# A change to a kernel

A Trainium2 kernel in Tile for eight cores. Each change is traced through the code before it is run; then its result is given, and at the end why.

## The inputs

From the reference program:

~~~python
kernel_name = 'mk_adj_preln_d1_adj_128_044989'
_drawn_inputs = setup_float32
def setup_float32(seed: int = 0):
    np.random.seed(seed)
    _w = jnp.asarray
    def _rec_inputs():
        import jax
        import jax.numpy as jnp
        _gk = jax.random.key(0)
        x = -0.003407 + 1.001 * jax.random.normal(jax.random.fold_in(_gk, 1), (3327, 128), jnp.float32)
        _a = jax.random.bernoulli(jax.random.fold_in(_gk, 2), 0.00240457, (3327, 3327))
        _a = jnp.logical_or(_a, jnp.swapaxes(_a, -1, -2))
        _a = jnp.logical_or(_a, jnp.eye(3327, dtype=bool))
        _af = _a.astype(jnp.float32)
        _af = _af * jax.random.uniform(jax.random.fold_in(_gk, 3), (3327, 3327), jnp.float32, 0.05, 5.06092)
        adj = _af
        return x, adj
    x, adj = _rec_inputs()
    def _L0_gnn_setup():
        import jax, jax.numpy as jnp
        import numpy as np
        N = 1024
        D = 128
        H = 8
        key = jax.random.key(0)
        ks = jax.random.split(key, 7)
        s = (D * H) ** (-0.5)
        return {'x': jax.random.normal(ks[0], (N, D), dtype=jnp.float32), 'spatial_encoding': jax.random.normal(ks[1], (N, N), dtype=jnp.float32), 'edge_encoding': jax.random.normal(ks[2], (N, N), dtype=jnp.float32), 'Wq': jax.random.normal(ks[3], (D * H, D), dtype=jnp.float32) * s, 'Wk': jax.random.normal(ks[4], (D * H, D), dtype=jnp.float32) * s, 'Wv': jax.random.normal(ks[5], (D * H, D), dtype=jnp.float32) * s, 'Wo': jax.random.normal(ks[6], (D, D * H), dtype=jnp.float32) * s}
    _L0_gnn_all = _L0_gnn_setup()
    _L0_gnn_in = {k: v for k, v in _L0_gnn_all.items() if k in ('Wq', 'Wk', 'Wv', 'Wo', )}
    del _L0_gnn_all
    return {
        "x": x,
        "adj": adj,
        "L0_gnn_Wq": _L0_gnn_in["Wq"],
        "L0_gnn_Wk": _L0_gnn_in["Wk"],
        "L0_gnn_Wv": _L0_gnn_in["Wv"],
        "L0_gnn_Wo": _L0_gnn_in["Wo"],
    }
def setup_float32(seed=0):
    import zlib
    import numpy as np
    out = dict(_drawn_inputs(seed))
    spreads = {}
    factors = {'L0_gnn_Wq': 8.0, 'L0_gnn_Wk': 8.0}
    for name, (base, spread) in spreads.items():
        noise = np.random.default_rng([zlib.crc32(name.encode()), seed]).standard_normal(out[name].shape)
        drawn = base * np.exp(spread * noise) if base else spread * noise
        out[name] = jnp.asarray(drawn.astype(out[name].dtype))
    for name, factor in factors.items():
        out[name] = (out[name] * factor).astype(out[name].dtype)
    return out
def setup_inputs():
    return {k: jnp.asarray(v).astype(jnp.bfloat16) for k, v in setup_float32(0).items()}
~~~

## The kernel

This version passes the check below. Lines that stand in the diff are not repeated here, as marked.

~~~python
import concourse.bass as bass
import concourse.tile as tile
from concourse import mybir
BF = mybir.dt.bfloat16
F32 = mybir.dt.float32
ACTF = mybir.ActivationFunctionType
ALU = mybir.AluOpType
AX = mybir.AxisListType
N = 3327
NP = 3328
D = 128
NB = 26
GN = 4
NQ = NP // GN
J = NQ // 104
CH = 416
# ... lines 17 to 26 stand in the diff
def kernel(tc, ins, outs):
    nc = tc.nc
    x, adj = ins["x"], ins["adj"]
    Wq, Wk, Wv, Wo = (ins["L0_gnn_W" + c] for c in "qkvo")
    out = outs[0]
    def geo(eng):
        pid = eng.partition_id()
        return pid // 4, pid % 4
# ... lines 35 to 199 stand in the diff
                nc.scalar.activation(E[:, 9 * g:9 * g + nb, j * 104:(j + 1) * 104],
# ... lines 201 to 219 stand in the diff
                for m0 in range(0, NB, 3):
                    nm = min(3, NB - m0)
                    for g0 in range(0, 4 * nm, 3):
                        groups.append((q, c, m0, nm, g0, min(3, 4 * nm - g0)))
        osbs = {}
        def finish_unit(q, c, avp):
            avs = wp.tile([128, CH], F32, name="avs")
            nc.vector.tensor_copy(avs[:], avp[:])
            yield "pe"
            pt = misc_tile([104, 4, 128], F32)
            for s in range(2):
                nc.tensor.transpose(pt[:, s, :], avs[:, s * 104:(s + 1) * 104], identf[:])
            yield "pe"
            for s in range(2, 4):
                nc.tensor.transpose(pt[:, s, :], avs[:, s * 104:(s + 1) * 104], identf[:])
            yield "dve"
            osb = osbs[q]
            pv = pt[:].rearrange("p s (a c) -> p s a c", a=4)
            rec = wp.tile([104, 4, 4, 1], F32, name="rec")
            nc.vector.reciprocal(rec[:], pv[:, :, :, 8:9])
            nc.vector.tensor_tensor(rec[:], rec[:],
                                    qmask[:, 4 * c:4 * c + 4].unsqueeze(2).unsqueeze(3).broadcast_to([104, 4, 4, 1]),
                                    ALU.mult)
            nc.vector.tensor_tensor(osb[:, :, 4 * c:4 * c + 4, :].rearrange("p a j c -> p j a c"),
                                    pv[:, :, :, 0:8], rec[:].broadcast_to([104, 4, 4, 8]), ALU.mult)
            if c == NCH - 1:
                nc.gpsimd.dma_start(heads_view(oflat, hg_g * 512 + 4 * q * HS + ng_g * (NQ * 8), NQ, 104),
# ... lines 247 to 253 stand in the diff
                pt = misc_tile([128, 1024], BF)
                for t in range(8):
                    nc.tensor.transpose(pt[:, t * 128:(t + 1) * 128], O[:, t * 128:(t + 1) * 128], identb[:])
                nc.vector.tensor_copy(OT[:], pt[:].rearrange("p (t r) -> p t r", t=8))
            else:
                nc.sync.dma_start_transpose(OT[:], src)
            yield "wait"
            yield "pe"
            py = misc_tile([128, 128], F32)
            for t in range(8):
                nc.tensor.matmul(py[:], OT[:, t, :], WTo[:, t, :], start=(t == 0), stop=(t == 7))
                if t == 3:
                    yield "pe"
# ... lines 267 to 280 stand in the diff
        lane = deque()
        lane2 = deque()
        state = {"cur": None, "need": None, "ready": 0, "cur2": None, "ready2": 0}
        def run_one(i, pe_ok):
            if state["cur"] is None:
# ... lines 286 to 300 stand in the diff
                    return
                state["cur2"] = lane2.popleft()
            if i < state["ready2"]:
                return
            try:
                next(state["cur2"])
# ... lines 307 to 387 stand in the diff
        with tc.collective(replica_groups=[list(range(8))], shared_outs=[every[:]], sems=1) as cc:
            (recv,) = cc.sems
            cc.remote_dma_broadcast_einops(every[:], ysend[:].rearrange("p k d -> p (k d)"),
                                           remote_sem=recv, repeat="R p f -> S p R f")
            cc.wait_inc(recv, 16, acquire=[every[:]])
        ev = every[:].rearrange("p r (k d) -> p r k d", d=128)
        fin = fp.tile([128, 2, RT, 128], BF, name="fin")
        edge = fp.tile([1, 4, 128], BF, name="edge")
        nc.sync.dma_start(edge[:], ev[127:128, 0:4, RT - 1, :])
        for hg in range(2):
            xr = xs if hg == 0 else fp.tile([128, RT, D], BF, name="xr1")
            r0 = 1663 * hg
            xr = fp.tile([128, RT, D], BF, name="xr%d" % hg)
            nc.sync.dma_start(xr[:], x[r0:r0 + RT * 128, :].rearrange("(t p) d -> p t d", p=128))
            acc = fp.tile([128, RT, 128], F32, name="acc%d" % hg)
            nc.vector.tensor_tensor(acc[:], xr[:], ev[:, 4 * hg, :, :], ALU.add)
            for r in range(1, 4):
                nc.vector.tensor_tensor(acc[:], acc[:], ev[:, 4 * hg + r, :, :], ALU.add)
            if hg == 1:
                for r in range(4):
                    nc.vector.tensor_tensor(acc[0:1, 0, :], acc[0:1, 0, :], edge[:, r, :], ALU.add)
            nc.vector.tensor_copy(fin[:, hg], acc[:])
        nc.sync.dma_start(out[0:1536, :].rearrange("(t p) d -> p t d", p=128), fin[:, 0, 0:12, :])
        nc.sync.dma_start(out[1536:1663, :], fin[0:127, 0, 12, :])
        nc.sync.dma_start(out[1663:3327, :].rearrange("(t p) d -> p t d", p=128), fin[:, 1])
~~~

## The check

Each version is built for the chip and then run in the instruction-level simulator with its race detector on. The run must end, and the outputs must be finite and agree with the reference within bounds. A version can fail by a data race, a semaphore race, a deadlock, NaN or inf, wrong values, a read of memory that it has not written, or a refusal by the build. The simulator fills memory that was never written with NaN and refuses most reads of bytes that still belong to an earlier tile. Tile gives a tile its slot at its first write; tiles of one tag take their slots in the order in which the code first writes them, while other ready work may be reordered; a deadlock over slots is found when the kernel is built.

## Change 1, to the kernel above

~~~diff
--- before.py
+++ after.py
@@ -17,10 +17,10 @@
 NCH = NQ // CH
 HL = 64
 NQUAD = HL // 4
-SEGS = [(0, 1), (0, 2), (1, 4), (3, 7), (6, 13)]
-SEG_OF = [0, 1, 2, 2] + [3] * 4 + [4] * 8
 RT = 13
 HS = N * 8
+TILE = 131072
+SEGS = [(4 * q * HS // TILE, min(RT, (4 * (q + 1) * HS + 519) // TILE + 1)) for q in range(NQUAD)]
 SCALE = 128.0 ** -0.5
 def input_shard_spec():
     return {}
@@ -35,165 +35,179 @@
     hg_s, ng_s = geo(nc.sync)
     hg_g, ng_g = geo(nc.gpsimd)
     from contextlib import ExitStack
+    PE, ACT, DVE = mybir.EngineType.PE, mybir.EngineType.Activation, mybir.EngineType.DVE
     with ExitStack() as st0:
         st = st0.enter_context(ExitStack())
         cp = st0.enter_context(tc.sbuf_pool(name="const", bufs=1))
         dp = st0.enter_context(tc.tile_pool(name="dram", bufs=1, space=bass.MemoryType.DRAM))
         ps = st.enter_context(tc.psum_pool(name="ps", bufs=1))
         wp = st.enter_context(tc.sbuf_pool(name="work", bufs=2))
-        adjp = st.enter_context(tc.sbuf_pool(name="adjp", bufs=2))
         ap_ = st.enter_context(tc.sbuf_pool(name="apool", bufs=3))
+        adjp = st.enter_context(tc.sbuf_pool(name="adjp", bufs=5))
+        st.enter_context(tc.manual_schedule(
+            engines={PE, ACT, DVE, mybir.EngineType.Pool, mybir.EngineType.SP}))
         def sc_tile(shape, dt):
             return ps.tile(shape, dt, tag="sc", bufs=2, name="sc")
         def misc_tile(shape, dt):
             return ps.tile(shape, dt, tag="misc", bufs=1, name="misc")
+        def a_tile():
+            return ap_.tile([128, 12, CH], BF, tag="A", name="A")
+        seg = [{c: dp.tile([(t1 - t0) * TILE + 40960], BF, name="seg%d%s" % (i, c)) for c in "qkv"}
+               for i, (t0, t1) in enumerate(SEGS)]
+        oflat = dp.tile([(RT + 1) * TILE], BF, name="oflat")
+        mtab = dp.tile([4, 104 * J], F32, name="mtab")
+        xs = cp.tile([128, RT, D], BF, name="xs")
+        xsrc = x[bass.ds(hg_s * 1663, RT * 128), :].rearrange("(t p) d -> p t d", p=128)
+        wts = {}
+        def load_w(c, w):
+            wn = wp.tile([128, 8, D], BF, name="wn", bufs=4)
+            nc.sync.dma_start(wn[:], w[:, :].rearrange("(t p) d -> p t d", p=128))
+            wts[c] = wn
+        def load_adj(j, an, pad=True):
+            r0 = ng_s * NQ + j
+            if j < J - 1:
+                nc.sync.dma_start(an[0:104, 0:N], adj[bass.ds(r0, 104, 8), :])
+            else:
+                nc.sync.dma_start(an[0:96, 0:N], adj[bass.ds(r0, 96, 8), :])
+                nc.sync.dma_start(an[96:103, 0:N], adj[bass.ds(r0 + 96 * 8, 7, 8), :])
+                nc.sync.dma_start(an[103:104, 0:N], adj[bass.ds((ng_s * 3327 + 2) // 4 + 831, 1), :])
+            if pad:
+                nc.gpsimd.memset(an[0:104, N:NP], -30000.0)
+            return an
+        def ad_tile(shape):
+            return adjp.tile(shape, BF, tag="ad", name="ad")
+        nc.sync.dma_start(xs[:, 0:2, :], xsrc[:, 0:2, :])
+        load_w("k", Wk)
+        load_w("q", Wq)
         identb = cp.tile([128, 128], BF, name="identb")
         identf = cp.tile([128, 128], F32, name="identf")
         nc.gpsimd.memset(identf[:], 0.0)
         nc.gpsimd.affine_select(out=identf[:], in_=identf[:], compare_op=ALU.not_equal, fill=1.0,
                                 base=0, pattern=[[-1, 128]], channel_multiplier=1)
-        nc.vector.tensor_copy(identb[:], identf[:])
         eps = cp.tile([128, 1], F32, name="eps")
         nc.vector.memset(eps[:], 1e-5)
-        zt = cp.tile([128, 1024], BF, name="zt")
-        nc.vector.memset(zt[:], 0.0)
-        seg = [{c: dp.tile([(t1 - t0 + 1) * 131072], BF, name="seg%d%s" % (i, c)) for c in "qkv"}
-               for i, (t0, t1) in enumerate(SEGS)]
-        oflat = dp.tile([(RT + 1) * 131072], BF, name="oflat")
-        mtab = dp.tile([4, 104 * J], F32, name="mtab")
-        xs = cp.tile([128, RT, D], BF, name="xs")
-        xsrc = x[bass.ds(hg_s * 1663, RT * 128), :].rearrange("(t p) d -> p t d", p=128)
-        nc.sync.dma_start(xs[:, 0:1, :], xsrc[:, 0:1, :])
-        wts = {}
-        for c, w in (("k", Wk), ("q", Wq), ("v", Wv)):
-            wn = wp.tile([128, 8, D], BF, name="wn", bufs=4)
-            nc.sync.dma_start(wn[:], w[:, :].rearrange("(t p) d -> p t d", p=128))
-            wts[c] = wn
-        nc.sync.dma_start(xs[:, 1:, :], xsrc[:, 1:, :])
-        wo_n = wp.tile([128, 8, 128], BF, name="wn", bufs=4)
-        nc.sync.dma_start(wo_n[:], Wo[:, :].rearrange("p (t k) -> p t k", t=8))
-        for c in "qkv":
-            for i, (t0, t1) in enumerate(SEGS):
-                nc.gpsimd.dma_start(seg[i][c][(t1 - t0) * 131072:].rearrange("(p f) -> p f", p=128), zt[:])
-        for t in range(RT + 1):
-            nc.gpsimd.dma_start(oflat[t * 131072:(t + 1) * 131072].rearrange("(p f) -> p f", p=128), zt[:])
-        mones = cp.tile([4, 104 * J], F32, name="mones")
-        nc.vector.memset(mones[:], 1.0)
-        mw = nc.gpsimd.dma_start(mtab[:, :], mones[:])
-        mzero = cp.tile([1, 1], F32, name="mzero")
-        nc.vector.memset(mzero[:], 0.0)
-        nc.gpsimd.dma_start(mtab[3:4, 104 * J - 1:104 * J], mzero[:])
-        qmask = cp.tile([104, J], F32, name="qmask")
-        nc.sync.dma_start(qmask[:], mtab[bass.ds(ng_s, 1), :].rearrange("o (p j) -> (o p) j", j=J))
+        nc.vector.tensor_copy(identb[:], identf[:])
+        an_pro = [a_tile()[:].rearrange("p a b -> p (a b)") for j in range(3)] + [ad_tile([112, NP])]
+        load_adj(0, an_pro[0])
+        Kp = cp.tile([128, NB, 4, 32], BF, name="Kp")
+        Qp = cp.tile([112, J, 4, 32], BF, name="Qp")
+        Vp = [cp.tile([128, NB, 4, 32], BF, name="Vp%d" % i) for i in range(2)]
+        nc.gpsimd.memset(Kp[:], 0.0)
+        nc.gpsimd.memset(Qp[:], 0.0)
+        nc.gpsimd.memset(Vp[0][:], 0.0)
+        nc.gpsimd.memset(Vp[0][:, :, :, 8:9], 1.0)
+        mv = cp.tile([128, RT, 2], F32, name="mv")
+        rstd = cp.tile([128, RT, 1], F32, name="rstd")
+        hT = cp.tile([128, RT * 128], BF, name="hT")
+        def ln_stat(t):
+            s6 = wp.tile([128, 6], F32, name="s6")
+            nc.vector.bn_stats(s6[:], xs[:, t, :])
+            nc.vector.bn_aggr(mv[:, t, :], s6[:])
+        def ln_rstd(t0, t1):
+            sd = wp.tile([128, RT, 1], F32, name="sd")
+            nc.scalar.activation(sd[:, t0:t1, :], mv[:, t0:t1, 1:2], ACTF.Ln, bias=eps[:])
+            nc.scalar.activation(rstd[:, t0:t1, :], sd[:, t0:t1, :], ACTF.Exp, scale=-0.5)
+        def ln_apply(t, h):
+            nc.vector.tensor_scalar(h, xs[:, t, :], mv[:, t, 0:1], rstd[:, t, :], ALU.subtract, ALU.mult)
         WT = {}
-        for c in ("k", "q", "v"):
+        def prep_w(c):
             pt = sc_tile([128, 1024], BF)
             for t in range(8):
                 nc.tensor.transpose(pt[:, t * 128:(t + 1) * 128], wts[c][:, t, :], identb[:])
             WT[c] = cp.tile([128, 1024], BF, name="WT" + c)
             nc.vector.tensor_copy(WT[c][:], pt[:])
-        def prep_wo():
-            pt = misc_tile([128, 1024], BF)
-            for t in range(8):
-                nc.tensor.transpose(pt[:, t * 128:(t + 1) * 128], wo_n[:, t, :], identb[:])
-            w = cp.tile([128, 8, 128], BF, name="WTo")
-            nc.vector.tensor_copy(w[:], pt[:].rearrange("p (t d) -> p t d", t=8))
-            return w
-        mv = cp.tile([128, RT, 2], F32, name="mv")
-        rstd = cp.tile([128, RT, 1], F32, name="rstd")
-        hT = cp.tile([128, RT * 128], BF, name="hT")
-        def ln_stats(t0, t1):
-            for t in range(t0, t1):
-                s6 = wp.tile([128, 6], F32, name="s6")
-                nc.vector.bn_stats(s6[:], xs[:, t, :])
-                nc.vector.bn_aggr(mv[:, t, :], s6[:])
-            sd = wp.tile([128, RT, 1], F32, name="sd")
-            nc.scalar.activation(sd[:, t0:t1, :], mv[:, t0:t1, 1:2], ACTF.Sqrt, bias=eps[:])
-            nc.vector.reciprocal(rstd[:, t0:t1, :], sd[:, t0:t1, :])
-        def ln_apply(t):
-            h = wp.tile([128, D], BF, name="h")
-            nc.vector.tensor_scalar(h[:], xs[:, t, :], mv[:, t, 0:1], rstd[:, t, :], ALU.subtract, ALU.mult)
-            return h
-        def store_rows(t, c, sb):
+        def store_rows(t, c, sb, which):
             for i, (t0, t1) in enumerate(SEGS):
-                if t0 <= t < t1:
-                    nc.sync.dma_start(seg[i][c][(t - t0) * 131072:(t - t0 + 1) * 131072]
+                if t0 <= t < t1 and i in which:
+                    nc.sync.dma_start(seg[i][c][(t - t0) * TILE:(t - t0 + 1) * TILE]
                                       .rearrange("(p f) -> p f", p=128), sb[:])
-        def project(t, c, pool_tile, copy):
-            sb = wp.tile([128, 1024], BF, name="pj", bufs=4)
+        qk2 = {c: cp.tile([128, 128, 1], F32, name="max2" + c) for c in "qk"}
+        for c in "qk":
+            nc.gpsimd.memset(qk2[c][:], 0.0)
+        def norms(c, sb):
+            n2 = wp.tile([128, 128, 1], F32, name="n2")
             for u in range(2):
-                pp = pool_tile([128, 512], F32)
+                sq = wp.tile([128, 64, 8], F32, name="sq", bufs=1)
+                v = sb[:, u * 512:(u + 1) * 512].rearrange("p (n c) -> p n c", c=8)
+                nc.gpsimd.tensor_tensor(sq[:], v, v, ALU.mult)
+                for w in (4, 2):
+                    nc.gpsimd.tensor_tensor(sq[:, :, 0:w], sq[:, :, 0:w], sq[:, :, w:2 * w], ALU.add)
+                nc.gpsimd.tensor_tensor(n2[:, u * 64:(u + 1) * 64, :], sq[:, :, 0:1], sq[:, :, 1:2], ALU.add)
+            return lambda: nc.vector.tensor_tensor(qk2[c][:], qk2[c][:], n2[:], ALU.max)
+        def project(t, c):
+            sb = wp.tile([128, 1024], BF, name="pj", bufs=3)
+            for u in range(2):
+                pp = misc_tile([128, 512], F32)
                 nc.tensor.matmul(pp[:], hT[:, t * 128:(t + 1) * 128], WT[c][:, u * 512:(u + 1) * 512],
                                  start=True, stop=True)
                 yield "dve"
-                copy(sb[:, u * 512:(u + 1) * 512], pp[:])
+                nc.vector.tensor_copy(sb[:, u * 512:(u + 1) * 512], pp[:])
                 if u == 0:
                     yield "pe"
-            store_rows(t, c, sb)
-        ln_stats(0, 1)
-        h0 = ln_apply(0)
-        pt0 = sc_tile([128, 128], BF)
-        nc.tensor.transpose(pt0[:], h0[:], identb[:])
-        nc.vector.tensor_scalar_max(hT[:, 0:128], pt0[:], 0.0)
-        for c in "kqv":
-            for _ in project(0, c, sc_tile, nc.any.tensor_copy):
-                pass
-        ln_stats(1, RT)
-        Kp = cp.tile([128, NB, 4, 32], BF, name="Kp")
-        Qp = cp.tile([112, J, 4, 32], BF, name="Qp")
-        Vp = [cp.tile([128, NB, 4, 32], BF, name="Vp%d" % i) for i in range(2)]
-        for tl in [Kp, Qp] + Vp:
-            nc.gpsimd.memset(tl[:], 0.0)
-        for tl in Vp:
-            nc.gpsimd.memset(tl[:, :, :, 8:9], 1.0)
+            store_rows(t, c, sb, range(NQUAD))
+            proj_done.add((t, c))
+            if c in "qk":
+                upd = norms(c, sb)
+                yield "wait"
+                upd()
+        proj_done = set((0, c) for c in "kqv")
+        def project0(c):
+            sb = wp.tile([128, 1024], BF, name="pj", bufs=3)
+            for u in range(2):
+                pp = sc_tile([128, 512], F32)
+                nc.tensor.matmul(pp[:], hT[:, 0:128], WT[c][:, u * 512:(u + 1) * 512], start=True, stop=True)
+                (nc.vector.tensor_copy if u == 0 else nc.scalar.copy)(sb[:, u * 512:(u + 1) * 512], pp[:])
+            store_rows(0, c, sb, [0])
+            return sb
         def heads_view(t, base, rows, parts):
             return (t[bass.ds(base, 4 * HS)].rearrange("(a r) -> a r", a=4)[:, 0:rows * 8]
                     .rearrange("a (p f) -> p a f", p=parts))
+        class Prep:
+            def __init__(self, q):
+                self.q = q
+                self.base = hg_s * 512 + (4 * q * HS - SEGS[q][0] * TILE)
+                self.KT = wp.tile([128, NB, 128], BF, name="KT")
+                self.QT = wp.tile([128, J, 112], BF, name="QT")
+                self.kn = wp.tile([128, 4, 208], BF, name="kn")
+                self.vn = wp.tile([128, 4, 208], BF, name="vn")
+                self.qn = wp.tile([104, 4, J * 8], BF, name="qn")
+                self.vp = Vp[q % 2]
+            def load_kv(self, c, dst):
+                for a in range(4):
+                    nc.sync.dma_start(dst[:, a, :], seg[self.q][c][bass.ds(self.base + a * HS, NP * 8)]
+                                      .rearrange("(p f) -> p f", p=128))
+            def load_k(self):
+                self.load_kv("k", self.kn)
+            def load_q(self):
+                nc.sync.dma_start(self.qn[:], heads_view(seg[self.q]["q"], self.base + ng_s * (NQ * 8), NQ, 104))
+            def load_v(self):
+                self.load_kv("v", self.vn)
+            def pads(self):
+                nc.gpsimd.tensor_copy(Kp[:, :, :, 0:8], self.kn[:].rearrange("p a (b c) -> p b a c", c=8))
+                nc.gpsimd.tensor_copy(Qp[0:104, :, :, 0:8], self.qn[:].rearrange("p a (b c) -> p b a c", c=8))
+            def transposes(self):
+                nc.sync.dma_start_transpose(self.KT[:], Kp[:].rearrange("p b a c -> p (b a c)"))
+                nc.sync.dma_start_transpose(self.QT[:], Qp[:].rearrange("p b a c -> p (b a c)"))
+            def pad_v(self):
+                nc.gpsimd.tensor_copy(self.vp[:, :, :, 0:8], self.vn[:].rearrange("p a (b c) -> p b a c", c=8))
         def quad_prep(q):
-            sgi = SEG_OF[q]
-            src = seg[sgi]
-            base_s = hg_s * 512 + (4 * q * HS - SEGS[sgi][0] * 131072)
-            KT = wp.tile([128, NB, 128], BF, name="KT")
-            QT = wp.tile([128, J, 112], BF, name="QT")
-            kn = wp.tile([128, 4, 208], BF, name="kn")
-            vn = wp.tile([128, 4, 208], BF, name="vn")
-            qn = wp.tile([104, 4, J * 8], BF, name="qn")
-            for a in range(4):
-                nc.sync.dma_start(kn[:, a, :], src["k"][bass.ds(base_s + a * HS, NP * 8)].rearrange("(p f) -> p f", p=128))
-            nc.sync.dma_start(qn[:], heads_view(src["q"], base_s + ng_s * (NQ * 8), NQ, 104))
-            for a in range(4):
-                nc.sync.dma_start(vn[:, a, :], src["v"][bass.ds(base_s + a * HS, NP * 8)].rearrange("(p f) -> p f", p=128))
-            vp = Vp[q % 2]
-            nc.gpsimd.tensor_copy(Kp[:, :, :, 0:8], kn[:].rearrange("p a (b c) -> p b a c", c=8))
-            nc.gpsimd.tensor_copy(Qp[0:104, :, :, 0:8], qn[:].rearrange("p a (b c) -> p b a c", c=8))
-            nc.sync.dma_start_transpose(KT[:], Kp[:].rearrange("p b a c -> p (b a c)"))
-            nc.sync.dma_start_transpose(QT[:], Qp[:].rearrange("p b a c -> p (b a c)"))
-            nc.gpsimd.tensor_copy(vp[:, :, :, 0:8], vn[:].rearrange("p a (b c) -> p b a c", c=8))
-            return KT, QT, vp
+            p = Prep(q)
+            p.load_k()
+            p.load_q()
+            p.load_v()
+            p.pads()
+            p.transposes()
+            p.pad_v()
+            return p.KT, p.QT, p.vp
         E = cp.tile([128, NB, NQ], BF, name="E")
-        def load_adj(j):
-            an = adjp.tile([104, NP], BF, name="an", bufs=2)
-            r0 = ng_s * NQ + j
-            if j < J - 1:
-                nc.sync.dma_start(an[:, 0:N], adj[bass.ds(r0, 104, 8), :])
-            else:
-                nc.sync.dma_start(an[0:96, 0:N], adj[bass.ds(r0, 96, 8), :])
-                nc.sync.dma_start(an[96:103, 0:N], adj[bass.ds(r0 + 96 * 8, 7, 8), :])
-                nc.sync.dma_start(an[103:104, 0:N], adj[bass.ds((ng_s * 3327 + 2) // 4 + 831, 1), :])
-            nc.gpsimd.memset(an[:, N:NP], -30000.0)
-            return an
-        prepped = quad_prep(0)
-        for j in range(4):
-            an = load_adj(j)
-            anp = adjp.tile([104, NB, 128], BF, name="anp", bufs=2)
-            src = an[:].rearrange("p (m b) -> p b m", b=NB)
-            if j % 2 == 0:
-                nc.vector.tensor_copy(anp[:], src)
-            else:
-                nc.scalar.copy(anp[:], src)
+        def early_perm(j):
+            anp = ad_tile([112, NB, 128])
+            nc.vector.tensor_copy(anp[0:104], an_pro[j][0:104, 0:NP].rearrange("p (m b) -> p b m", b=NB))
+            return anp
+        def early_E(j, anp):
             pt = sc_tile([128, 3, 1024], BF)
             for b in range(NB):
-                nc.tensor.transpose(pt[:, b // 9, (b % 9) * 104:(b % 9 + 1) * 104], anp[:, b, :],
+                nc.tensor.transpose(pt[:, b // 9, (b % 9) * 104:(b % 9 + 1) * 104], anp[0:104, b, :],
                                     identb[0:104, 0:104])
             for g in range(3):
                 nb = min(9, NB - 9 * g)
@@ -201,19 +215,91 @@
                                      pt[:, g, 0:nb * 104].rearrange("p (b q) -> p b q", b=nb),
                                      ACTF.Exp, scale=2.0)
         def late_E(j):
-            an = load_adj(j)
-            anp = adjp.tile([112, NB, 128], BF, name="anp", bufs=2)
+            an = load_adj(j, ad_tile([112, NP]))
+            anp = ad_tile([112, NB, 128])
             nc.gpsimd.memset(anp[96:112, :, :], 0.0)
-            nc.gpsimd.tensor_copy(anp[0:104], an[:].rearrange("p (m b) -> p b m", b=NB))
-            et = adjp.tile([128, NB, 112], BF, name="et", bufs=1)
+            nc.gpsimd.tensor_copy(anp[0:104], an[0:104].rearrange("p (m b) -> p b m", b=NB))
+            et = ad_tile([128, NB, 112])
             nc.sync.dma_start_transpose(et[:], anp[:].rearrange("p b m -> p (b m)"))
             for g in range(0, NB, 9):
                 yield "act"
                 nb = min(9, NB - g)
                 nc.scalar.activation(E[:, g:g + nb, j * 104:(j + 1) * 104], et[:, g:g + nb, 0:104],
                                      ACTF.Exp, scale=2.0)
+        h01 = wp.tile([128, 2, D], BF, name="h01", bufs=1)
+        ln_stat(0)
+        ln_stat(1)
+        ln_rstd(0, 2)
+        for t in range(2):
+            ln_apply(t, h01[:, t, :])
+        pt0 = sc_tile([128, 256], BF)
+        for t in range(2):
+            nc.tensor.transpose(pt0[:, t * 128:(t + 1) * 128], h01[:, t, :], identb[:])
+        nc.vector.tensor_scalar_max(hT[:, 0:256], pt0[:], 0.0)
+        prep_w("k")
+        sb0 = {"k": project0("k")}
+        prep_w("q")
+        sb0["q"] = project0("q")
+        load_w("v", Wv)
+        load_adj(1, an_pro[1])
+        p0 = Prep(0)
+        p0.load_k()
+        p0.load_q()
+        load_adj(2, an_pro[2])
+        anp0 = early_perm(0)
+        prep_w("v")
+        sb0["v"] = project0("v")
+        p0.pads()
+        p0.transposes()
+        early_E(0, anp0)
+        anp1 = early_perm(1)
+        early_E(1, anp1)
+        p0.load_v()
+        load_adj(3, an_pro[3])
+        p0.pad_v()
+        prepped = p0.KT, p0.QT, p0.vp
+        anp2 = early_perm(2)
+        early_E(2, anp2)
+        anp3 = early_perm(3)
+        early_E(3, anp3)
+        zt = cp.tile([128, 1024], BF, name="zt")
+        nc.vector.memset(zt[:], 0.0)
+        nc.gpsimd.memset(Vp[1][:], 0.0)
+        nc.gpsimd.memset(Vp[1][:, :, :, 8:9], 1.0)
+        for c in "kqv":
+            store_rows(0, c, sb0[c], range(1, NQUAD))
+        for c in "qkv":
+            n = (SEGS[-1][1] - SEGS[-1][0]) * TILE
+            nc.sync.dma_start(seg[-1][c][n:n + 1024].rearrange("(p f) -> p f", p=1), zt[0:1, :])
+        upd0 = [norms(c, sb0[c]) for c in "qk"]
+        nc.sync.dma_start(xs[:, 2:, :], xsrc[:, 2:, :])
+        wo_n = wp.tile([128, 8, 128], BF, name="wn", bufs=4)
+        nc.sync.dma_start(wo_n[:], Wo[:, :].rearrange("p (t k) -> p t k", t=8))
+        mones = wp.tile([4, 104 * J], F32, name="mones", bufs=1)
+        nc.gpsimd.memset(mones[:], 1.0)
+        mzero = cp.tile([1, 1], F32, name="mzero")
+        nc.gpsimd.memset(mzero[:], 0.0)
+        qmask = cp.tile([104, J], F32, name="qmask")
+        def setup_rest():
+            nc.gpsimd.dma_start(mtab[:, :], mones[:])
+            nc.gpsimd.dma_start(mtab[3:4, 104 * J - 1:104 * J], mzero[:])
+            nc.gpsimd.dma_start(qmask[:], mtab[bass.ds(ng_g, 1), :].rearrange("o (p j) -> (o p) j", j=J))
+            yield
+            for upd in upd0:
+                upd()
+            for t in range(RT + 1):
+                nc.gpsimd.dma_start(oflat[t * TILE:(t + 1) * TILE].rearrange("(p f) -> p f", p=128), zt[:])
+                if t % 4 == 3:
+                    yield
+        def prep_wo():
+            pt = misc_tile([128, 1024], BF)
+            for t in range(8):
+                nc.tensor.transpose(pt[:, t * 128:(t + 1) * 128], wo_n[:, t, :], identb[:])
+                if t % 4 == 3:
+                    yield "pe" if t == 3 else "dve"
+            nc.vector.tensor_copy(WTo[:], pt[:].rearrange("p (t d) -> p t d", t=8))
+        WTo = cp.tile([128, 8, 128], BF, name="WTo")
         ysend = cp.tile([128, RT, 128], BF, name="ysend")
-        WTo = prep_wo()
         groups = []
         for q in range(NQUAD):
             for c in range(NCH):
@@ -247,7 +333,7 @@
                                     osb[:].rearrange("p a j c -> p a (j c)"))
         def proj_out(k, last=False):
             OT = wp.tile([128, 8, 128], BF, name="OT")
-            src = oflat[k * 131072:(k + 1) * 131072].rearrange("(p f) -> p f", p=128)
+            src = oflat[k * TILE:(k + 1) * TILE].rearrange("(p f) -> p f", p=128)
             if last:
                 O = wp.tile([128, 1024], BF, name="O", bufs=1)
                 nc.sync.dma_start(O[:], src)
@@ -267,14 +353,19 @@
             yield "dve"
             nc.vector.tensor_copy(ysend[:, k, :], py[:])
         def hT_rest():
-            hall = wp.tile([128, RT - 1, D], BF, name="hall", bufs=1)
-            for t in range(1, RT):
-                nc.vector.tensor_scalar(hall[:, t - 1, :], xs[:, t, :], mv[:, t, 0:1], rstd[:, t, :],
-                                        ALU.subtract, ALU.mult)
+            for t in range(2, RT):
+                ln_stat(t)
+                if t % 2:
+                    yield "dve"
+            ln_rstd(2, RT)
+            yield "wait"
+            hall = wp.tile([128, RT - 2, D], BF, name="hall", bufs=1)
+            for t in range(2, RT):
+                ln_apply(t, hall[:, t - 2, :])
                 if t % 3 == 0:
                     yield "dve"
             nc.vector.tensor_scalar_max(hall[:], hall[:], 0.0)
-            nc.sync.dma_start_transpose(hT[:, 128:].rearrange("d (t r) -> d t r", r=128),
+            nc.sync.dma_start_transpose(hT[:, 256:].rearrange("d (t r) -> d t r", r=128),
                                         hall[:].rearrange("p t d -> p (t d)"))
             yield "wait"
         from collections import deque
@@ -286,15 +377,20 @@
                 if not lane:
                     return
                 state["cur"] = lane.popleft()
-                state["need"] = "start"
-                state["ready"] = i
+                state["need"] = "pe"
+                state["ready"] = max(i, state["ready"])
             if i < state["ready"] or (state["need"] == "pe" and not pe_ok):
                 return
             try:
+                prev = state["need"]
                 state["need"] = next(state["cur"])
-                state["ready"] = i + (8 if state["need"] == "wait" else 1)
+                if prev == "pe" and state["need"] == "dve":
+                    state["need"] = next(state["cur"])
+                    prev = "dve"
+                state["ready"] = i + (8 if state["need"] == "wait" else 3 if state["need"] == "pe" and prev == "dve" else 1)
             except StopIteration:
                 state["cur"] = None
+                state["ready"] = i + 3
         def run_two(i):
             if state["cur2"] is None:
                 if not lane2:
@@ -307,81 +403,84 @@
                 state["ready2"] = i + 3
             except StopIteration:
                 state["cur2"] = None
-        def drain_lane():
-            while state["cur"] is not None or lane:
+        def drain_lane(upto=None):
+            while (state["cur"] is not None or lane) and (upto is None or not upto <= proj_done):
                 state["ready"] = 0
                 run_one(1 << 30, True)
-        tile_plan = {0: [1], 1: [2, 3], 2: [4, 5], 3: [6], 4: [7, 8], 5: [9, 10], 6: [11, 12]}
-        pend_av, pend_fin = deque(), deque()
+        pend_mul, pend_av = deque(), deque()
         done_k = 0
         A = avp = None
         ops = {0: prepped}
-        muls = {}
         LAG = 3
         def emit_av(q, c, m, Atile, ml, av_t):
             vp = ops[q][2]
             for a in range(4):
                 nc.tensor.matmul(av_t[32 * a:32 * a + 32, :], vp[:, m, a, :], Atile[:, 4 * ml + a, :],
                                  start=(m == 0), stop=(m == NB - 1), tile_position=(0, 32 * a))
-        with tc.manual_schedule(engines={mybir.EngineType.PE, mybir.EngineType.Activation, mybir.EngineType.DVE}):
-            for i, (q, c, m0, nm, g0, gn) in enumerate(groups):
-                if m0 == 0 and g0 == 0:
-                    avp = ps.tile([128, CH], F32, tag="av", bufs=1, name="avp")
-                    if c == 0:
-                        osbs[q] = wp.tile([104, 4, J, 8], BF, name="osb")
-                        if q == 0:
-                            lane.append(hT_rest())
-                            for j in range(4, J):
-                                lane2.append(late_E(j))
-                        for t in tile_plan.get(q, []):
-                            for cc in "kqv":
-                                lane.append(project(t, cc, misc_tile, nc.vector.tensor_copy))
-                        while done_k < RT - 1 and 16384 * (done_k + 1) <= 4 * N * (q - 1):
-                            lane.append(proj_out(done_k))
-                            done_k += 1
-                    elif q + 1 < NQUAD:
-                        drain_lane()
-                        ops[q + 1] = quad_prep(q + 1)
-                if g0 == 0:
-                    A = ap_.tile([128, 12, CH], BF, name="A")
-                KT, QT, _ = ops[q]
-                cs = c * CH
-                sc = sc_tile([128, 3, 512], F32)
-                for s in range(gn):
-                    m, a = m0 + (g0 + s) // 4, (g0 + s) % 4
-                    nc.tensor.matmul(sc[:, s, 0:CH], KT[32 * a:32 * a + 32, m, :],
-                                     QT[32 * a:32 * a + 32, 4 * c:4 * c + 4, 0:104], start=True, stop=True)
-                nc.scalar.activation(A[:, g0:g0 + gn, :], sc[:, 0:gn, 0:CH], ACTF.Exp, scale=SCALE)
-                run_two(i)
-                had_av = False
-                while pend_av and pend_av[0][0] <= i - LAG:
-                    _, args = pend_av.popleft()
-                    emit_av(*args)
-                    had_av = True
-                    if args[2] == NB - 1:
-                        pend_fin.append(finish_unit(args[0], args[1], args[5]))
-                if pend_fin:
-                    f = pend_fin.popleft()
+        def emit_mul(i, args):
+            q, c, m, Atile, ml, _ = args
+            Am = Atile[:, 4 * ml:4 * ml + 4, :]
+            nc.vector.tensor_tensor(Am, Am, E[:, m:m + 1, c * CH:c * CH + CH].broadcast_to([128, 4, CH]), ALU.mult)
+            pend_av.append((i, args))
+        for i, (q, c, m0, nm, g0, gn) in enumerate(groups):
+            if m0 == 0 and g0 == 0:
+                avp = ps.tile([128, CH], F32, tag="av", bufs=1, name="avp")
+                if c == 0:
+                    osbs[q] = wp.tile([104, 4, J, 8], BF, name="osb")
+                    if q + 1 < RT:
+                        for cc in "kqv":
+                            lane.append(project(q + 1, cc))
+                    if q == 0:
+                        lane.append(hT_rest())
+                        lane.append(prep_wo())
+                        for j in range(4, J):
+                            lane2.append(late_E(j))
+                        lane2.append(setup_rest())
+                    while done_k < RT - 1 and 16384 * (done_k + 1) <= 4 * N * (q - 1):
+                        lane.append(proj_out(done_k))
+                        done_k += 1
+                elif q + 1 < NQUAD:
+                    drain_lane({(t, cc) for t in range(*SEGS[q + 1]) for cc in "kqv"})
+                    ops[q + 1] = quad_prep(q + 1)
+            if g0 == 0:
+                A = a_tile()
+            KT, QT, _ = ops[q]
+            sc = sc_tile([128, 3, 512], F32)
+            for s in range(gn):
+                m, a = m0 + (g0 + s) // 4, (g0 + s) % 4
+                nc.tensor.matmul(sc[:, s, 0:CH], KT[32 * a:32 * a + 32, m, :],
+                                 QT[32 * a:32 * a + 32, 4 * c:4 * c + 4, 0:104], start=True, stop=True)
+            nc.scalar.activation(A[:, g0:g0 + gn, :], sc[:, 0:gn, 0:CH], ACTF.Exp, scale=SCALE)
+            run_two(i)
+            had_av = False
+            while pend_av and pend_av[0][0] <= i - LAG:
+                _, args = pend_av.popleft()
+                emit_av(*args)
+                had_av = True
+                if args[2] == NB - 1:
+                    f = finish_unit(args[0], args[1], args[5])
                     next(f)
                     lane.appendleft(f)
-                run_one(i, not had_av)
-                for ml in range(nm):
-                    if g0 <= 4 * ml + 3 < g0 + gn:
-                        m = m0 + ml
-                        Am = A[:, 4 * ml:4 * ml + 4, :]
-                        nc.vector.tensor_tensor(Am, Am, E[:, m:m + 1, cs:cs + CH].broadcast_to([128, 4, CH]),
-                                                ALU.mult)
-                        pend_av.append((i, (q, c, m, A, ml, avp)))
-            while pend_av:
-                _, args = pend_av.popleft()
-                emit_av(*args)
-            drain_lane()
-            for _ in finish_unit(NQUAD - 1, NCH - 1, avp):
+                    if state["cur"] is None:
+                        state["ready"] = i + 3
+            run_one(i, not had_av)
+            while pend_mul:
+                emit_mul(i - 1, pend_mul.popleft())
+            for ml in range(nm):
+                if g0 <= 4 * ml + 3 < g0 + gn:
+                    pend_mul.append((q, c, m0 + ml, A, ml, avp))
+        while pend_mul:
+            emit_mul(i, pend_mul.popleft())
+        while pend_av:
+            _, args = pend_av.popleft()
+            emit_av(*args)
+        drain_lane()
+        for _ in finish_unit(NQUAD - 1, NCH - 1, avp):
+            pass
+        while done_k < RT:
+            for _ in proj_out(done_k, True):
                 pass
-            while done_k < RT:
-                for _ in proj_out(done_k, True):
-                    pass
-                done_k += 1
+            done_k += 1
         st.close()
         fp = st0.enter_context(tc.sbuf_pool(name="fin", bufs=1))
         every = fp.tile([128, 8, RT * 128], BF, name="every")
~~~

### Trace

1. The diff, in order.
   - Constants: `SEGS` becomes one segment per quad, and `TILE` replaces 131072.
   - Setup: the manual schedule now covers PE, ACT, DVE, Pool and SP from the start. `adjp` has 5 bufs with one tag `ad`, and tag `A` also holds `an_pro`.
   - LayerNorm: `ln_stat`, `ln_rstd` (Ln then Exp) and `ln_apply` replace the Sqrt form.
   - `project` gains `norms`, which uses tags `sq` (bufs=1) and `n2` (pool default). `pj` drops to bufs=3.
   - `Prep` splits the quad loads. The prologue is reordered, and `setup_rest` and `prep_wo` become generators.
   - Scheduler: `run_one` takes two steps for pe then dve, `drain_lane` takes `upto`, and multiplies are deferred through `pend_mul`.

2. Segment bounds. HS = 3327·8 = 26616, so 4·HS = 106464.
   - q=0: `(0, 106983//131072+1)` = (0,1).
   - q=1: start 106464//131072 = 0, end 213447//131072+1 = 2.
   - q=15: start 1596960//131072 = 12, end min(13, 1703943//131072+1 = 13) = 13.
   - The last quad's read is base 24096 + 512 + 3·26616 + 26624 = 131080 elements, 8 past the one tile. The line `seg[-1][c][n:n + 1024]` stores zeros there.
   - q=0 reaches 512+79848+26624 = 106984, inside tile 0.
   - Bounds and coverage close on those numbers.

3. Tag `A` (bufs=3) in the prologue. Three `an_pro` views take the three slots at `load_adj(0..2)`. Their readers `early_perm(0..2)` are all written before the loop's first `a_tile()` write. The releases precede the demand, so this closes.

4. Tag `ad` (bufs=5). First writes go anp0, anp1, `an_pro[3]`, anp2, anp3, which is five. The readers of all five, `early_E` and `early_perm(3)`, precede `late_E(4)`. Each `late_E` then takes an, anp and et, with their readers in order. This closes too.

5. Tag `pj` (bufs=3). sb0 k, q and v fill it. Their readers are the stores to segments 0 and 1..15, plus `upd0 = [norms(c, sb0[c]) for c in "qk"]`, whose Pool work on `sb` is issued at once. All of these come before the first `project`, so the slots come free.

6. Tag `n2`. The line is `n2 = wp.tile([128, 128, 1], F32, name="n2")` with no `bufs`, in the pool `work` with `bufs=2`. Each call of `norms` writes one n2 on Pool and returns a lambda. Only calling that lambda, `nc.vector.tensor_tensor(qk2[c][:], qk2[c][:], n2[:], ALU.max)`, issues the last read.
   - In the prologue `upd0` creates two n2 tiles, for q and k. That occupies both slots.
   - Their last reads are issued only by `for upd in upd0: upd()` in `setup_rest`, after its first yield.
   - Question: does any `norms` run before that point?

7. Time of `setup_rest` in lane2.
   - For q=0 the loop appends `late_E(4)` to `late_E(7)`, then `setup_rest()`.
   - `late_E` yields at g = 0, 9 and 18 (NB=26), so it takes four calls. The printed line sets `ready2 = i + 3` after each yield.
   - Calls fall at about i = 0, 3, 6, 9, and the next generator begins at 10. Four generators end near i = 39.
   - `setup_rest` starts near 40, and `upd0` is called near 43. Lines of `run_two` between are left out, but FIFO order alone puts `upd0` after all four late tiles.

8. Time of the first `project` in the lane.
   - At i=0, with q=0, `lane.append(project(q + 1, cc))` runs for k, q and v ahead of `hT_rest` and `prep_wo`. Part of `run_one`'s neighbourhood is left out, but its own body is printed.
   - i=0: `cur` is project(1,"k"), need "pe", and no AV has been emitted. The matmul u=0 issues and yields "dve". The double step issues the copy and yields "pe", so ready = 3.
   - i=3: the first multiply is deferred. Group 1 (g0=3, gn=3, ml=0) enters `pend_mul`, is emitted at i=2 with stamp 1, and its AV goes at i=4. So `had_av` is false at i=3 and the step runs: matmul u=1, the copy, `store_rows`, `norms("k", sb)`, then yield "wait", ready = 11.
   - i=11: `upd()` for (1,k) is issued on DVE if the PE test allows; need is "wait", so it does.

9. Is that order forced?
   - The third n2's first write, Pool at i=3, needs a slot, and both belong to the `upd0` tiles. The slot is released by the DVE max of `upd0`, written near i=43.
   - DVE is in `manual_schedule`, so it keeps code order, and the VectorE queue is strict FIFO by the Trainium skill's PSUM page. The DVE max for (1,k), written near i=11, precedes the `upd0` max.
   - That (1,k) max reads the third n2, so it waits for the Pool write.
   - Cycle: the Pool write of n2 #3 waits for the release of n2 #1; that waits for the `upd0` max; that stands behind the (1,k) max on DVE; that waits for the Pool write of n2 #3.

10. Does anything break the cycle? The first slot belongs to `norms("q", sb0["q"])`, the second to "k", and both readers sit in the same `upd0` loop, so neither frees sooner. `drain_lane` at i=35 only advances `lane`, never `lane2`, so it cannot bring `upd0` forward. Pool is also held in code order, so the `late_E` copies behind the blocked n2 write stall too. The cycle holds independently of timings.

11. Remaining places, briefly. `hT[:, 0:256]` is written in the prologue, and project(1) uses 128:256, so it does not need `hT_rest`; project(2) comes in a later quad, after it. `proj_done` starts with the t=0 entries, so the `upto` set can be met. `ysend`, `edge` and the final sums are unchanged.

12. Weighing. Segment coverage, `A`, `ad` and `pj` close. Tag `n2` has two slots, both pinned by readers queued on DVE behind a reader of the third tile, and that is certain on every schedule. The forecast is a deadlock over slots, expected at build time.

Verdict before the run: it deadlocks (chance of passing: 4 in 100).

### Result

The version deadlocked.

~~~text
concourse.bass_interp.DeadlockException: Deadlock detected!
Tile n2_516 (needed by I-521, InstTensorTensor from kernel.py::135) is waiting for a slot of tag 'n2' (without tag= or offset=, a tile's tag is its name) of pool 'work' (bufs=2); all of that tag's slots are held by n2_442, n2_453.
If the tiles on a line above must be live at the same time, raise bufs= for their tag or give some of them another tag.
Core 0, ins I-523, InstTensorTensor from kernel.py::132 deadlocked waiting for instruction I-521, InstTensorTensor from kernel.py::135 to start in instruction I-523
Core 0, ins I-524, InstTensorTensor from kernel.py::134 deadlocked waiting for instruction I-523, InstTensorTensor from kernel.py::132 to complete in instruction I-524
Core 0, ins I-525, InstTensorTensor from kernel.py::134 deadlocked waiting for instruction I-523, InstTensorTensor from kernel.py::132 to complete in instruction I-525
Core 0, ins I-525, InstTensorTensor from kernel.py::134 deadlocked waiting for instruction I-524, InstTensorTensor from kernel.py::134 to complete in instruction I-525
Core 0, ins I-526, InstTensorTensor from kernel.py::135 deadlocked waiting for instruction I-523, InstTensorTensor from kernel.py::132 to complete in instruction I-526
Core 0, ins I-526, InstTensorTensor from kernel.py::135 deadlocked waiting for instruction I-525, InstTensorTensor from kernel.py::134 to complete in instruction I-526
Core 0, ins I-526, InstTensorTensor from kernel.py::135 deadlocked waiting for instruction I-524, InstTensorTensor from kernel.py::134 to complete in instruction I-526
Core 0, ins I-593, InstMemset from kernel.py::75 deadlocked waiting for instruction I-526, InstTensorTensor from kernel.py::135 to start in instruction I-593
Core 0, ins I-595, InstMemset from kernel.py::220 deadlocked waiting for instruction I-593, InstMemset from kernel.py::75 to start in instruction I-595
Core 0, ins I-596, InstTensorCopy from kernel.py::221 deadlocked wa
~~~

## Trying a fix

Steps 6 to 9 found this: n2_516 is the third n2, while n2_442 and n2_453 are `upd0`'s. A repair needs one more slot, for the lane's single pending maximum. Separately, `drain_lane` leaves `ready` near `1 << 30`, freezing the lane; resetting it mends that.

~~~diff
--- before.py
+++ after.py
@@ -126,5 +126,5 @@
             nc.gpsimd.memset(qk2[c][:], 0.0)
         def norms(c, sb):
-            n2 = wp.tile([128, 128, 1], F32, name="n2")
+            n2 = wp.tile([128, 128, 1], F32, name="n2", bufs=3)
             for u in range(2):
                 sq = wp.tile([128, 64, 8], F32, name="sq", bufs=1)
@@ -408,4 +408,5 @@
                 state["ready"] = 0
                 run_one(1 << 30, True)
+            state["ready"] = 0
         pend_mul, pend_av = deque(), deque()
         done_k = 0
~~~

Each lane maximum precedes the next `norms`, so three n2 slots suffice, for 512 more bytes per partition; a rough total stays below 208 KiB. Without the reset, `hT_rest` would freeze at i=35 and `appendleft` would put unit 1's finish before unit 0's, storing a half-written `osb`. With it, unit 0 finishes near i=66, after the `qmask` load at i=40. Other reordered Pool and SP work remains the main risk. Chance of passing: 77 in 100.

The patched version passed the check.

The run confirms that the build ends and the outputs agree, though the patched version was not run on a chip. The third `n2` slot cures the deadlock, adds no order and gives up no overlap, only 512 bytes per partition. No run tested the reset of `ready` alone, so the frozen lane and the half-written `osb` rest on the code. Issuing the `upd0` maxima before the group loop would be another place to mend.

## Why change 1 failed

The rule is that tiles of one tag share its `bufs` slots, and a slot is freed only after the last access to the tile, here its last read. The message names it. Before the change there was no `norms`, so no last read of an `n2` tile was put off into another lane.

A second rule follows from the code, though no run failed by it: a counter compared with `i` must be left on the scale of `i`, or set back to it before it is next compared. The old `run_one` set `state["ready"] = i` when it took a generator, and so wiped out what `drain_lane` left; `max(i, state["ready"])` keeps it.

On a chip. The build stops while the instructions are being ordered, so no program exists and nothing reaches a chip.

The trace in hindsight. Steps 6 to 9 decided it, and they hold on the two held slots, the third write and the DVE order.

Step 2 has one false number: 1703943//131072 is 13, so with the 1 added it is 14, not 13; `min(RT, ...)` still gives 13, so the segment (12,13) and the rest of the step stand. Step 5 counts too many stores: of segments 1 to 15 only segment 1, which is (0, 2), holds tile 0, so `store_rows` with t=0 writes there alone; those stores still come before the first `project`. Step 10 holds. The groups of one c are eight blocks of three key tiles with four groups each, and a last block of two key tiles with three, so 35 groups, and `drain_lane` is first called at i=35. The trace does not look at the value of `ready` that this call leaves.

Steps 7 and 8 are wrong that lines of `run_two` and around `run_one` are left out: the kernel and the diff together print them all, and they bear out the counts of both steps.

To carry over. When a helper returns a deferred last read of its tile, count the most such tiles that are open at once, and compare with the tag's `bufs`, especially where engines are held to code order.
